# A change to a kernel

A Trainium2 kernel in Tile. Each change is traced through the code before it is run; then its result is given, and at the end why.

## The inputs

From the reference program:

~~~python
kernel_name = 'mk_adj_resnorm_d2_adj_512_b29884'
def setup_inputs(seed: int = 0):
    np.random.seed(seed)
    _w = jnp.asarray
    def _rec_inputs():
        import jax
        import jax.numpy as jnp
        _gk = jax.random.key(seed)
        x = -0.0005207 + 1.001 * jax.random.normal(jax.random.fold_in(_gk, 1), (4096, 512), jnp.float32)
        _a = jax.random.bernoulli(jax.random.fold_in(_gk, 2), 0.0078125, (4096, 4096))
        _af = _a.astype(jnp.float32)
        adj = _af
        return x, adj
    x, adj = _rec_inputs()
    def _L0_gnn_setup():
        import jax, jax.numpy as jnp
        import numpy as np
        N = 4096
        IN = 512
        D = 128
        H = 4
        SLOPE = 0.2
        NEG = -1e+30
        key = jax.random.key(seed)
        ks = jax.random.split(key, 8)
        stdv = 1.0 / np.sqrt(H * D)
        inputs = jax.random.normal(ks[0], (N, IN), jnp.float32)
        adjacency = jax.random.randint(ks[1], (N, N), 0, 2).astype(jnp.float32)
        weight = jax.random.uniform(ks[2], (IN, H * D), jnp.float32, -stdv, stdv)
        weight_u = jax.random.uniform(ks[3], (H, D, 1), jnp.float32, -1.0, 1.0)
        weight_v = jax.random.uniform(ks[4], (H, D, 1), jnp.float32, -1.0, 1.0)
        bias = jax.random.uniform(ks[5], (1, H * D), jnp.float32, -stdv, stdv)
        proj_w = jax.random.normal(ks[6], (IN, H * D), jnp.float32) * 0.02
        proj_b = jnp.zeros((H * D,), jnp.float32)
        return {'inputs': inputs, 'adjacency': adjacency, 'weight': weight, 'weight_u': weight_u, 'weight_v': weight_v, 'bias': bias, 'proj_w': proj_w, 'proj_b': proj_b}
    _L0_gnn_all = _L0_gnn_setup()
    _L0_gnn_in = {k: v for k, v in _L0_gnn_all.items() if k in ('weight', 'weight_u', 'weight_v', 'bias', 'proj_w', 'proj_b', )}
    del _L0_gnn_all
    def _L1_gnn_setup():
        import jax, jax.numpy as jnp
        import numpy as np
        N = 4096
        INPUT_DIM = 512
        KEY_DIM = 64
        OUT_DIM = 512
        N_HEADS = 8
        IDENTITY_BIAS = 0.01
        MASK_VAL = 1e+16
        def _xavier(key, shape, gain=np.sqrt(2.0)):
            std = gain * np.sqrt(2.0 / (shape[-2] + shape[-1]))
            return jax.random.normal(key, shape, dtype=jnp.float32) * np.float32(std)
        key = jax.random.key(seed)
        kx, ka, kk, kq, kv, ko = jax.random.split(key, 6)
        node_matrix = jax.random.normal(kx, (N, INPUT_DIM), dtype=jnp.float32)
        adjacency_matrix = jax.random.bernoulli(ka, 0.01, (N, N)).astype(jnp.float32)
        Wks = _xavier(kk, (N_HEADS, INPUT_DIM, KEY_DIM))
        Wqs = _xavier(kq, (N_HEADS, INPUT_DIM, KEY_DIM))
        Wvs = _xavier(kv, (N_HEADS, INPUT_DIM, KEY_DIM))
        Wo = _xavier(ko, (N_HEADS, KEY_DIM, OUT_DIM))
        return {'node_matrix': node_matrix, 'adjacency_matrix': adjacency_matrix, 'Wks': Wks, 'Wqs': Wqs, 'Wvs': Wvs, 'Wo': Wo}
    _L1_gnn_all = _L1_gnn_setup()
    _L1_gnn_in = {k: v for k, v in _L1_gnn_all.items() if k in ('Wks', 'Wqs', 'Wvs', 'Wo', )}
    del _L1_gnn_all
    return {
        "x": x,
        "adj": adj,
        "L0_gnn_weight": _L0_gnn_in["weight"],
        "L0_gnn_weight_u": _L0_gnn_in["weight_u"],
        "L0_gnn_weight_v": _L0_gnn_in["weight_v"],
        "L0_gnn_bias": _L0_gnn_in["bias"],
        "L0_gnn_proj_w": _L0_gnn_in["proj_w"],
        "L0_gnn_proj_b": _L0_gnn_in["proj_b"],
        "L1_gnn_Wks": _L1_gnn_in["Wks"],
        "L1_gnn_Wqs": _L1_gnn_in["Wqs"],
        "L1_gnn_Wvs": _L1_gnn_in["Wvs"],
        "L1_gnn_Wo": _L1_gnn_in["Wo"],
    }
~~~

## The kernel

This version passes the check below. Parts that the changes do not touch are left out, as marked.

~~~python
from contextlib import ExitStack
import concourse.bass as bass
import concourse.tile as tile
from concourse import mybir
from concourse.masks import make_identity
from concourse._compat import with_exitstack
F32 = mybir.dt.float32
BF16 = mybir.dt.bfloat16
I32 = mybir.dt.int32
F8 = mybir.dt.float8e4
AF = mybir.ActivationFunctionType
ALU = mybir.AluOpType
AX = mybir.AxisListType
DRAM = bass.MemoryType.DRAM
PSUM = bass.MemoryType.PSUM
P = 128
EPS = 1e-5
NEG = -1e30
SLOPE = 0.2
MASK_VAL = 1e16
IDENTITY_BIAS = 0.01
LOWEST = -3.0e38
F_MAX = 40.0
SUM_MIN = 1e-20
SUM_MAX = 1e30
class Later:
    def __init__(self):
        self.n = 0
        self.todo = []
    def at(self, steps, fn):
        self.todo.append((self.n + steps, fn))
    def step(self):
        self.n += 1
        due = [fn for n, fn in self.todo if n <= self.n]
        self.todo = [(n, fn) for n, fn in self.todo if n > self.n]
        for fn in due:
            fn()
    def flush(self):
        while self.todo:
            self.step()
# ... lines 41 to 57 left out
):
    nc = tc.nc
    N, D = x.shape
    H0, D0, _ = weight_u.shape
    H1, _, KD = wks.shape
    NT = N // P
    NG = NT // 4
    KC = D // P
    PW = 1024
    NP = N // PW
    BT = PW // P
    LA = 6
    HP = P // KD
    const = ctx.enter_context(tc.tile_pool(name="gconst", bufs=1))
    small = ctx.enter_context(tc.tile_pool(name="gsmall", bufs=3))
    dram = ctx.enter_context(tc.tile_pool(name="gdram", bufs=1, space=DRAM))
    ident = const.tile([P, P], F32, name="ident")
    make_identity(nc, ident)
    minus_half = const.tile([P, 1], F32, name="minus_half")
    nc.gpsimd.memset(minus_half, -0.5)
    base_d = [dram.tile([P, D], F32, name=f"base_d{i}") for i in range(NT)]
    x1_d = [dram.tile([P, D], F32, name=f"x1_d{i}") for i in range(NT)]
    q_d = [dram.tile([P, KC, 4, P], F32, name=f"q_d{g}") for g in range(NG)]
    def rows(src, g):
        return src[g * 4 * P:(g + 1) * 4 * P, :].rearrange("(t p) d -> p t d", p=P)
    def on_all_partitions(src, n):
        return bass.AP(tensor=src.tensor, offset=src.offset, ap=[[0, P], [1, n]])
    def layernorm(dst, y):
        st = small.tile([P, 6], F32, name="bn_st")
        nc.vector.bn_stats(st, y)
        mv = small.tile([P, 2], F32, name="bn_mv")
        nc.vector.bn_aggr(mv, st)
        ve = small.tile([P, 1], F32, name="bn_ve")
        nc.gpsimd.tensor_scalar(ve, mv[:, 1:2], EPS, None, op0=ALU.add)
        rs = small.tile([P, 1], F32, name="bn_rs")
        nc.gpsimd.tensor_tensor(rs, ve, minus_half, op=ALU.pow)
        nc.vector.tensor_scalar(dst, y, mv[:, 0:1], rs, op0=ALU.subtract, op1=ALU.mult)
    def transpose_group(dst, src, psum, tag):
        for c in range(KC):
            p = psum.tile([P, 4, P], F32, name=tag)
            for t in range(4):
                nc.tensor.transpose(p[:, t, :], src[:, t, c * P:(c + 1) * P], ident)
            if c % 2:
                nc.vector.tensor_copy(dst[:, c, :], p.rearrange("p t r -> p (t r)"))
            else:
                nc.scalar.activation(dst[:, c, :], p.rearrange("p t r -> p (t r)"), AF.Copy)
    def attention(heads, width, values, front, finish, ring, work, psum, copy_engine):
        pending = []
        state = {}
        def drain():
            if pending:
                pending.pop(0)()
        def products(i, h, c, k, pt):
            def go():
                o = state[i]["o"]
                for b in range(4):
                    j = c * BT + k * 4 + b
                    nc.tensor.matmul(o[:, h * width:(h + 1) * width], pt[:, b, :],
                                     values[:, j, h * width:(h + 1) * width],
                                     start=(j == 0), stop=(j == NT - 1))
                if h == heads - 1 and j == NT - 1:
                    s = state.pop(i)
                    finish(i, s["o"], s["nm"], s["sums"])
            return go
        def back(i, h, c):
            s = state[i]
            if h == 0 and c == 0:
                s["o"] = psum.tile([P, heads * width], F32, name="o_ps", bufs=1)
            z = s.pop((h, c))
            nc.scalar.activation(z, z, AF.Exp, bias=s["nm"][:, h:h + 1], scale=1.0,
                                 accum_out=s["sums"][:, h, c:c + 1])
            for k in range(BT // 4):
                p = psum.tile([P, 4, P], F32, name="t_ps", bufs=2)
# ... lines 131 to 133 left out
                pt = work.tile([P, 4, P], F32, name="pt", bufs=3)
# ... lines 135 to 141 left out
        for n in range(len(steps) + LA):
            if n < len(steps):
                i, h, c = steps[n]
                if h == 0 and c == 0:
                    state[i] = {
                        "nm": small.tile([P, heads], F32, name="nm"),
                        "sums": small.tile([P, heads, NP], F32, name="sums"),
                    }
                if c == 0:
                    mx = small.tile([P, NP], F32, name="mx")
                z = ring.tile([P, PW], F32, name="z")
# ... lines 153 to 161 left out
    def one_over_sums(sums, heads):
        total = small.tile([P, heads], F32, name="total")
        nc.vector.tensor_reduce(total, sums, AX.X, ALU.add)
        rinv = small.tile([P, heads], F32, name="rinv")
        nc.vector.reciprocal(rinv, total)
        return rinv
    with tc.tile_pool(name="l0", bufs=1) as l0:
        support = l0.tile([P, NT, D], F32, name="support")
        f1_b = l0.tile([P, H0, N], F32, name="f1_b")
        f2 = l0.tile([P, NT, H0], F32, name="f2")
        with tc.tile_pool(name="l0s", bufs=2) as sp, \
                tc.tile_pool(name="l0sp", bufs=2, space=PSUM) as ps:
            w_sb = sp.tile([P, KC, D], F32, name="w_sb", bufs=1)
            pw_sb = sp.tile([P, KC, D], F32, name="pw_sb", bufs=1)
            uv = sp.tile([P, 2, D], F32, name="uv", bufs=1)
            bb = sp.tile([P, 2, D], F32, name="bb", bufs=1)
            xs = {}
            def load_x(g):
                xs[g] = sp.tile([P, 4, D], F32, name="x_sb")
                nc.sync.dma_start(xs[g], rows(x, g))
# ... lines 182 to 189 left out
            for g in range(NG):
                if g + 1 < NG:
                    load_x(g + 1)
                xg = xs.pop(g)
                xT = sp.tile([P, KC, 4 * P], F32, name="xT")
                transpose_group(xT, xg, ps, "t_ps")
                f1 = sp.tile([P, 4, H0], F32, name="f1")
                for t in range(4):
                    i = 4 * g + t
                    s_ps = ps.tile([P, D], F32, name="s_ps")
# ... lines 200 to 202 left out
                    b_ps = ps.tile([P, D], F32, name="b_ps")
# ... lines 204 to 207 left out
                    for k, f in ((0, f1[:, t, :]), (1, f2[:, i, :])):
                        prod = sp.tile([P, H0, D0], F32, name="prod")
# ... lines 210 to 212 left out
                    base = sp.tile([P, D], F32, name="base")
# ... lines 214 to 216 left out
                for h in range(H0):
                    p = ps.tile([P, 4, P], F32, name="f_ps")
# ... lines 219 to 223 left out
        with tc.tile_pool(name="l0w", bufs=2) as wp, \
                tc.tile_pool(name="l0r", bufs=LA + 2) as ring, \
                tc.tile_pool(name="l0p", bufs=1, space=PSUM) as ps:
            adjs = {}
            bases = {}
            def load_adj(i, c):
                adjs[i, c] = wp.tile([P, PW], F32, name="adj_sb", bufs=NP + 1)
                nc.sync.dma_start(adjs[i, c], adj[i * P:(i + 1) * P, c * PW:(c + 1) * PW])
            def front0(i, h, c, z, m):
                if i == 0 and h == 0:
                    load_adj(0, c)
                if h == 1 and c == 0:
                    bases[i] = wp.tile([P, D], F32, name="y0")
# ... lines 237 to 242 left out
                pen = wp.tile([P, PW], F32, name="pen")
# ... lines 244 to 249 left out
            def finish0(i, o, nm, sums):
                rinv = one_over_sums(sums, H0)
                nc.vector.scalar_tensor_tensor(rinv, nm, -NEG, rinv, op0=ALU.not_equal,
                                               op1=ALU.mult)
                agg = wp.tile([P, H0, D0], F32, name="agg", bufs=1)
                nc.vector.tensor_mul(agg, o.rearrange("p (h d) -> p h d", h=H0),
                                     rinv[:, :, None].to_broadcast([P, H0, D0]))
                y = bases.pop(i)
                nc.vector.tensor_add(y, y, agg.rearrange("p h d -> p (h d)"))
                layernorm(y, y)
                nc.sync.dma_start(x1_d[i], y)
            attention(H0, D0, support, front0, finish0, ring, wp, ps, lambda k: "scalar")
    with tc.tile_pool(name="l1", bufs=1) as l1:
        kT = l1.tile([P, KC, N], F32, name="kT")
        v = l1.tile([P, NT, D], F32, name="v")
        wo_sb = l1.tile([P, KC, D], F32, name="wo_sb")
        nc.scalar.dma_start(wo_sb, wo.rearrange("(c a) k e -> (a k) c e", a=HP))
        with tc.tile_pool(name="l1s", bufs=2) as sp, \
                tc.tile_pool(name="l1sp", bufs=2, space=PSUM) as ps:
            w3 = {}
            for name, src in (("wk", wks), ("wv", wvs), ("wq", wqs)):
                w3[name] = sp.tile([P, KC, H1, KD], F32, name=name, bufs=1)
# ... lines 272 to 276 left out
            def load_x1(g):
                x1s[g] = sp.tile([P, 4, D], F32, name="x1_sb")
                for t in range(4):
                    nc.sync.dma_start(x1s[g][:, t, :], x1_d[4 * g + t])
            load_x1(0)
            for g in range(NG):
                if g + 1 < NG:
                    load_x1(g + 1)
                xT = sp.tile([P, KC, 4 * P], F32, name="x1T", bufs=1)
                transpose_group(xT, x1s.pop(g), ps, "t_ps")
                qg = sp.tile([P, KC, 4 * P], F32, name="q_sb", bufs=1)
                for m in range(KC):
                    k_ps = ps.tile([P, 4 * P], F32, name="k_ps")
# ... lines 290 to 293 left out
                    q_ps = ps.tile([P, 4 * P], F32, name="q_ps")
# ... lines 295 to 299 left out
                for t in range(4):
                    v_ps = ps.tile([P, D], F32, name="v_ps")
# ... lines 302 to 305 left out
        with tc.tile_pool(name="l1w", bufs=2) as wp, \
                tc.tile_pool(name="l1r", bufs=LA + 2) as ring, \
                tc.tile_pool(name="l1p", bufs=1, space=PSUM) as ps:
# ... lines 309 to 311 left out
            def load_q(i):
                qs[i] = wp.tile([P, KC, P], F32, name="qT")
                nc.sync.dma_start(qs[i], q_d[i // 4][:, :, i % 4, :])
            def load_pen(i, c):
                a = wp.tile([P, PW], F32, name="pen_sb", bufs=NP + 1)
                nc.sync.dma_start(a, adj[i * P:(i + 1) * P, c * PW:(c + 1) * PW])
                d = i * P - c * PW
                diag = 0 <= d < PW
                if diag:
                    nc.vector.tensor_tensor(a[:, d:d + P], a[:, d:d + P], ident, op=ALU.max)
                nc.gpsimd.tensor_scalar(a, a, -1.0, MASK_VAL, op0=ALU.add, op1=ALU.mult)
                if diag:
                    nc.vector.scalar_tensor_tensor(a[:, d:d + P], ident, IDENTITY_BIAS,
                                                   a[:, d:d + P], op0=ALU.mult, op1=ALU.add)
                pens[i, c] = a
            def front1(i, h, c, z, m):
                if i == 0 and h == 0:
                    if c == 0:
                        load_q(0)
                    load_pen(0, c)
                if h == 1 and c == 0:
                    x1t[i] = wp.tile([P, D], F32, name="y1")
# ... lines 334 to 337 left out
                s_ps = ps.tile([P, PW], F32, name="s_ps", bufs=2)
# ... lines 339 to 348 left out
            def finish1(i, o, nm, sums):
                rinv = one_over_sums(sums, H1)
                o_sb = wp.tile([P, H1, KD], F32, name="o_sb", bufs=1)
# ... lines 352 to 354 left out
                t_ps = ps.tile([P, KC, P], F32, name="m_ps")
                for c in range(KC):
                    nc.tensor.transpose(t_ps[:, c, :], flat[:, c * P:(c + 1) * P], ident)
                oT = wp.tile([P, KC, P], F32, name="oT", bufs=1)
                nc.vector.tensor_copy(oT, t_ps)
                y_ps = ps.tile([P, D], F32, name="m_ps")
                for c in range(KC):
                    nc.tensor.matmul(y_ps, oT[:, c, :], wo_sb[:, c, :],
                                     start=(c == 0), stop=(c == KC - 1))
                y = x1t.pop(i)
                nc.vector.tensor_add(y, y, y_ps)
                layernorm(y, y)
                nc.sync.dma_start(out[i * P:(i + 1) * P, :], y)
# ... lines 368 to 386 left out
):
    nc = tc.nc
    N, D = x.shape
    H0, D0, _ = weight_u.shape
    H1, _, KD = wks.shape
    NT = N // P
    G = 512
    NG = N // G
    GT = G // P
    KC = D // P
    HP = P // KD
    NP1 = H1 // HP
    CH = 8
    NCH = NT // CH
    W0 = D0 + 1
    W = 1024
    NW = N // W
    WT = W // P
    CJ = 4
    NCJ = NT // CJ
    BK = 3
    MS = 64
    MA = 32
    ctx.enter_context(tc.manual_schedule())
    main = ctx.enter_context(ExitStack())
    const = main.enter_context(tc.tile_pool(name="const", bufs=1))
    small = main.enter_context(tc.tile_pool(name="small", bufs=6))
    dram = main.enter_context(tc.tile_pool(name="dram", bufs=1, space=DRAM))
    ident = const.tile([P, P], F32, name="ident")
    make_identity(nc, ident)
    minus_half = const.tile([P, 1], F32, name="minus_half")
    nc.gpsimd.memset(minus_half, -0.5)
    ones = const.tile([P, KD], F32, name="ones")
    nc.gpsimd.memset(ones, 1.0)
    ident_e = const.tile([P, P], F32, name="ident_e")
    nc.vector.tensor_scalar(ident_e, ident, 1.0100501670841679, None, op0=ALU.mult)
    most = const.tile([P, NG * NP1], F32, name="most")
    total = const.tile([P, NG * NP1], F32, name="total")
    base_d = [dram.tile([P, D], F32, name=f"base_d{i}") for i in range(NT)]
    x1_d = [dram.tile([P, D], F32, name=f"x1_d{i}") for i in range(NT)]
    sup_d = [dram.tile([P, NT, W0], F32, name=f"sup_d{h}") for h in range(H0)]
    fr_d = [dram.tile([2, H0, W], F32, name=f"fr_d{w}") for w in range(NW)]
    adj_d = [[dram.tile([W, CJ * P], BF16, name=f"adj_d{w}_{c}") for c in range(NCJ)]
             for w in range(NW)]
    adjT_d = [[dram.tile([P, CJ, W], F8, name=f"adjT_d{w}_{c}") for c in range(NCJ)]
              for w in range(NW)]
    x1T_d = [dram.tile([P, KC, G], F32, name=f"x1T_d{g}") for g in range(NG)]
    k_d = [[dram.tile([P, 2, G], F32, name=f"k_d{m}_{c}") for c in range(NCH)]
           for m in range(NP1)]
    v_d = [[dram.tile([P, CH, P], F32, name=f"v_d{m}_{c}") for c in range(NCH)]
           for m in range(NP1)]
    q_d = [[dram.tile([P, G], F32, name=f"q_d{m}_{g}") for g in range(NG)]
           for m in range(NP1)]
    def on_all_partitions(src, n):
        return bass.AP(tensor=src.tensor, offset=src.offset, ap=[[0, P], [1, n]])
    def normal_factors(y):
        st = small.tile([P, 6], F32, name="bn_st")
        nc.vector.bn_stats(st, y)
        mv = small.tile([P, 2], F32, name="bn_mv")
        nc.vector.bn_aggr(mv, st)
        ve = small.tile([P, 1], F32, name="bn_ve")
        nc.gpsimd.tensor_scalar(ve, mv[:, 1:2], EPS, None, op0=ALU.add)
        rs = small.tile([P, 1], F32, name="bn_rs")
        nc.gpsimd.tensor_tensor(rs, ve, minus_half, op=ALU.pow)
        nb = small.tile([P, 1], F32, name="bn_nb")
# ... lines 452 to 454 left out
    def count_ok(count):
        ok = small.tile([P, 8], F32, name="ok")
        ends = small.tile([P, 6], F32, name="ends")
        for n, op in ((0, ALU.max), (2, ALU.min)):
            nc.vector.tensor_reduce(ends[:, 2 + n:4 + n],
                                    span[:, :, n:n + 2].rearrange("p g k -> p k g"), AX.X, op)
        nc.vector.tensor_reduce(ends[:, 0:1], total, AX.X, ALU.add)
        nc.vector.tensor_reduce(ends[:, 1:2], most, AX.X, ALU.add)
        for n, (value, limit, op) in enumerate((
                (ends[:, 2:3], F_MAX, ALU.is_le), (ends[:, 3:4], F_MAX, ALU.is_le),
                (ends[:, 4:5], -F_MAX, ALU.is_ge), (ends[:, 5:6], -F_MAX, ALU.is_ge),
                (ends[:, 0:1], SUM_MAX, ALU.is_le), (ends[:, 1:2], 1.0 / SUM_MIN, ALU.is_le))):
            nc.vector.tensor_scalar(ok[:, n:n + 1], value, limit, None, op0=op)
        all_ok = small.tile([P, 1], F32, name="all_ok")
        nc.vector.tensor_reduce(all_ok, ok[:, 0:6], AX.X, ALU.min)
        nc.tensor.matmul(count, all_ok, ones[:, 0:1], start=True, stop=True)
        nc.vector.tensor_copy(counted, count)
    def wait_by_tile(name, bufs, **kw):
        return tc.tile_pool(name=name, bufs=bufs, reuse_waits="tile", **kw)
    span = const.tile([P, NG, 4], F32, name="span")
    counted = const.tile([1, 1], I32, name="counted")
    right = main.enter_context(ExitStack())
    xp = right.enter_context(tc.tile_pool(name="xp", bufs=2, space=PSUM, side="right"))
    later = Later()
    with tc.tile_pool(name="l0", bufs=NG) as l0, \
            tc.tile_pool(name="l0t", bufs=NCJ) as adjT_p, \
            tc.tile_pool(name="l0w", bufs=2) as wp, \
            tc.tile_pool(name="op", bufs=6, space=PSUM) as op:
        LA = 3
# ... lines 484 to 488 left out
        def narrow(w, c):
            if w:
                token = small.tile([P, 1], F32, name="token")
                nc.vector.memset(token, 0.0)
                seen = small.tile([P, 1], F32, name="seen")
                nc.gpsimd.tensor_copy(seen, token)
            nc.gpsimd.dma_start(adj_d[w][c],
                                adj[w * W:(w + 1) * W, c * CJ * P:(c + 1) * CJ * P])
        def turn_in0(w, c):
            stage[w, c] = adjT_p.tile([P, CJ, W], BF16, name="stage", bufs=2)
            nc.sync.dma_start_transpose(stage[w, c], adj_d[w][c])
        def shrink(w, c, k):
            if k == 0:
                adjT[w, c] = pools[w % 2][0].tile([P, CJ, W], F8, name="adjT", bufs=NCJ)
            nc.scalar.activation(adjT[w, c][:, k, :], stage[w, c][:, k, :], AF.Copy,
                                 saturate=False)
        def keep(w, c):
            nc.sync.dma_start(adjT_d[w][c], adjT[w, c])
        def values(n, g):
            sup[n, g] = pools[n % 2][1].tile([P, GT, W0], F32, name="sup_t", bufs=NG)
            return sup[n, g]
        def load_fr(w, h):
            fr_t[w, h] = wp.tile([P, 2, W], F32, name="fr_t")
            src = fr_d[w]
            nc.sync.dma_start(
                fr_t[w, h],
                bass.AP(tensor=src.tensor, offset=src.offset + h * W,
                        ap=[[0, P], [H0 * W, 2], [1, W]]))
        def front(w, h, j):
            fr = fr_t[w, h]
            if j % 2 == 0:
                z = wp.tile([P, 2, W], F8, name="z")
# ... lines 521 to 524 left out
                az = wp.tile([P, 2, W], F8, name="az")
# ... lines 526 to 529 left out
            p = wp.tile([P, W], F32, name="p", bufs=LA + 1)
# ... lines 531 to 534 left out
        with tc.tile_pool(name="l0s", bufs=2) as sp:
            w_sb = [sp.tile([P, D], F32, name=f"w_sb{c}", bufs=1) for c in range(KC)]
            pw_sb = [sp.tile([P, D], F32, name=f"pw_sb{c}", bufs=1) for c in range(KC)]
            uv = sp.tile([P, 2, D], F32, name="uv", bufs=1)
            bb = sp.tile([P, 2, D], F32, name="bb", bufs=1)
            xs = {}
            def load_x(g):
                for t in range(GT):
                    i = g * GT + t
                    xs[i] = sp.tile([P, D], F32, name="x_sb", bufs=3 * GT)
                    nc.sync.dma_start(xs[i], x[i * P:(i + 1) * P, :])
# ... lines 546 to 555 left out
            def factors(g, s4):
                t0, t1 = g * GT, (g + 1) * GT
                a = sp.tile([P, GT, H0], F32, name="aj")
                nc.scalar.activation(a, fs[g][:, 0], AF.Exp)
                dj[g] = l0.tile([P, GT, H0], F32, name="dj")
                nc.scalar.activation(dj[g], fs[g][:, 0], AF.Exp, scale=SLOPE - 1.0)
                fr = sp.tile([P, 2, H0, GT], F32, name="fr")
# ... lines 563 to 577 left out
                def rest():
                    p = op.tile([P, G], F32, name="o_ps")[0:2 * H0 * GT, 0:P]
                    nc.tensor.transpose(p, fr.rearrange("p k h t -> p (k h t)"), ident)
                    row = sp.tile([2 * H0 * GT, P], F32, name="fr_row")
                    nc.vector.tensor_copy(row, p)
                    r0 = g * G % W
                    nc.sync.dma_start(
                        fr_d[g * G // W][:, :, r0:r0 + G].rearrange(
                            "k h (t r) -> (k h) t r", r=P), row)
# ... lines 587 to 597 left out
            def turn_x(g, c):
                if c == 0:
                    xTs[g] = sp.tile([P, KC, G], F32, name="xT")
                p = xp.tile([P, GT, P], F32, name="x_ps")
                for t in range(GT):
                    nc.tensor.transpose(p[:, t, :], xs[g * GT + t][:, c * P:(c + 1) * P], ident)
                dst = xTs[g][:, c, :]
                if c % 2:
                    nc.vector.tensor_copy(dst, p.rearrange("p t r -> p (t r)"))
                else:
                    nc.scalar.activation(dst, p.rearrange("p t r -> p (t r)"), AF.Copy)
            for c in range(KC):
                turn_x(0, c)
            for g in range(NG):
                xg = [xs[g * GT + t] for t in range(GT)]
                xT = xTs.pop(g)
                if g == 0:
                    nc.gpsimd.tensor_add(bb[:, 0, :], bb[:, 0, :], bb[:, 1, :])
                for t in range(GT):
                    nc.gpsimd.tensor_tensor(xg[t], xg[t], bb[:, 0, :], op=ALU.add)
                fs[g] = l0.tile([P, 2, GT, H0], F32, name="f")
                s4 = sp.tile([P, GT, H0, W0], F32, name="s4")
                for t in range(GT):
                    i = g * GT + t
                    if t == 1 and g + 2 < NG:
                        load_x(g + 2)
                    for fn in beside.get(i, []):
                        fn()
                    s_ps = op.tile([P, G], F32, name="o_ps")
                    for c in range(KC):
                        nc.tensor.matmul(s_ps, xT[:, c, t * P:(t + 1) * P], w_sb[c],
                                         start=(c == 0), stop=(c == KC - 1))
                    if g + 1 < NG and t == GT - 1:
                        turn_x(g + 1, t)
                    b_ps = op.tile([P, G], F32, name="o_ps")
                    for c in range(KC):
                        nc.tensor.matmul(b_ps, xT[:, c, t * P:(t + 1) * P], pw_sb[c],
                                         start=(c == 0), stop=(c == KC - 1))
                    if g + 1 < NG and t < GT - 1:
                        turn_x(g + 1, t)
                    nc.scalar.activation(s4[:, t, :, 0:D0],
                                         s_ps.rearrange("p (h d) -> p h d", h=H0), AF.Copy)
                    for k in range(2):
                        prod = sp.tile([P, H0, D0], F32, name="prod")
# ... lines 642 to 645 left out
                    base = sp.tile([P, D], F32, name="base", bufs=4)
# ... lines 647 to 652 left out
        wk = turn_p.tile([P, KC, H1, KD], F32, name="wk", bufs=1)
        xTs = {}
        def load_w(dst, src, c):
            nc.sync.dma_start(dst[:, c], src[:, c * P:(c + 1) * P, :].rearrange("h p k -> p h k"))
        def load_xT(g):
            xTs[g] = turn_p.tile([P, KC, G], F32, name="xT1")
            nc.sync.dma_start(xTs[g], x1T_d[g])
        with wait_by_tile("l0v", 2) as vp:
            pools[1] = vp, vp
            def beside_unit(w, h, j):
                n = w * H0 + h
                if j == 2 * LA and n + 1 < len(passes):
                    w1, h1 = passes[n + 1]
                    load_fr(w1, h1)
# ... lines 667 to 669 left out
                if w + 1 < NW:
                    for c in range(NCJ):
# ... lines 672 to 677 left out
                        for k in range(CJ):
                            if u == 58 + 9 * c + 4 * k // 3:
                                shrink(w + 1, c, k)
                elif u % 4 == 0 and NT <= u < NT + 4 * KC:
                    load_w(wk, wks, (u - NT) // 4)
                elif h == H0 - 1 and j in (NT // 2, NT // 2 + CJ):
                    load_xT((j - NT // 2) // CJ)
            def finish(w, h, o):
                if h == 0:
                    agg_t[w] = turn_p.tile([P, WT, H0, D0], F32, name="agg", bufs=1)
                rinv = {}
                def invert(k):
                    width = min(BK, WT - k * BK)
                    den = small.tile([P, BK], F32, name="den")
                    nc.vector.tensor_scalar(den[:, 0:width], o[k][:, 0:width, D0], 1e-30, None,
                                            op0=ALU.max)
                    rinv[k] = small.tile([P, BK], F32, name="rinv")
                    nc.vector.reciprocal(rinv[k][:, 0:width], den[:, 0:width])
                def divide(t):
                    k, b = t // BK, t % BK
                    nc.scalar.activation(agg_t[w][:, t, h, :], o[k][:, b, 0:D0], AF.Copy,
                                         scale=rinv[k][:, b:b + 1])
# ... lines 700 to 706 left out
            def add_base(w, t):
                nc.gpsimd.dma_start(agg_t[w][:, t].rearrange("p h d -> p (h d)"),
                                    base_d[w * WT + t], accum_op=ALU.add)
            def close(w, t):
                i = w * WT + t
                y = agg_t[w][:, t].rearrange("p h d -> p (h d)")
                rs, nb = normal_factors(y)
                def normalise():
                    nc.scalar.activation(y, y, AF.Identity, bias=nb, scale=rs)
                    nc.sync.dma_start(x1_d[i], y)
                later.at(6, normalise)
                later.at(8 if w + 1 < NW else 11, lambda: turn(y, i))
            def turn(y, i):
                p = xp.tile([P, KC, P], F32, name="x_ps")
                for c in range(KC):
                    nc.tensor.transpose(p[:, c, :], y[:, c * P:(c + 1) * P], ident)
                later.at(2, lambda: turned(p, i))
            def turned(p, i):
                x1T = turn_p.tile([P, KC, P], F32, name="x1T", bufs=4)
                nc.scalar.activation(x1T, p, AF.Copy)
                nc.sync.dma_start(x1T_d[i // GT][:, :, i % GT * P:(i % GT + 1) * P], x1T)
            for n, (w, h, j) in enumerate(steps):
                if n + LA < len(steps):
                    beside_unit(*steps[n + LA])
                    front(*steps[n + LA])
                if j == 0:
                    o_t[w, h] = [op.tile([P, G], F32, name="o_ps")[:, 0:BK * W0].rearrange(
                        "p (b d) -> p b d", b=BK) for _ in range((WT + BK - 1) // BK)]
                o = o_t[w, h]
                p = p_t.pop((w, h, j))
                s = sup[w * H0 + h, j // GT][:, j % GT, :]
                for t in range(WT):
                    nc.tensor.matmul(o[t // BK][:, t % BK, :], p[:, t * P:(t + 1) * P], s,
                                     start=(j == 0 and t % BK == 0), stop=(j == NT - 1),
                                     skip_group_check=True)
                if j == NT - 1:
                    finish(w, h, o_t.pop((w, h)))
                later.step()
            for _ in range(4 + WT):
                later.step()
    with wait_by_tile("l1", 1) as l1, wait_by_tile("l1a", 2) as lp, \
            wait_by_tile("l1p", 3, space=PSUM) as ps:
        wo_sb = l1.tile([P, KC, D], F32, name="wo_sb")
        nc.scalar.dma_start(wo_sb, wo.rearrange("(c a) k e -> (a k) c e", a=HP))
        kt, vt, qt, at, mdt, pt, pw, q_sum, o_t, o_sb, on_t = ({} for _ in range(11))
        def load_adjT(w, c):
            at[w, c] = lp.tile([P, CJ, W], F8, name="adjT1", bufs=NCJ + 3)
            nc.sync.dma_start(at[w, c], adjT_d[w][c])
        def mask(g, j):
            r = g * G % W
            return at[g * G // W, j // CJ][:, j % CJ, r:r + G]
        def finish_md(g, t):
            if t == 0:
                mdt[g] = lp.tile([P, GT, G], F32, name="md", bufs=1)
            nc.scalar.activation(mdt[g][:, t, :], mask(g, g * GT + t), AF.Copy)
            d = mdt[g][:, t, t * P:(t + 1) * P]
            nc.vector.tensor_tensor(d, d, ident_e, op=ALU.max)
        def load_kv(g, m, c):
            kt[g, m, c] = lp.tile([P, 2 * G], F32, name="k_sb", bufs=3)
            nc.sync.dma_start(kt[g, m, c], k_d[m][c].rearrange("p a r -> p (a r)"))
            vt[g, m, c] = lp.tile([P, CH, P], F32, name="v_sb", bufs=3)
            nc.sync.dma_start(vt[g, m, c], v_d[m][c])
        def load_q(g, m):
            qt[g, m] = lp.tile([P, G], F32, name="q_sb")
            nc.sync.dma_start(qt[g, m], q_d[m][g])
        def score(g, m, j):
            s = ps.tile([P, HP, G], F32, name="s_ps")
            a = j % CH * P
            k = kt[g, m, j // CH]
            for c in range(0, P, MS):
                for e in range(HP):
                    r = slice(e * KD, (e + 1) * KD)
                    nc.tensor.matmul(s[c:c + MS, e, :], k[r, a + c:a + c + MS],
                                     qt[g, m][r, :], start=True, stop=True)
            return s
        first = {}
        with wait_by_tile("l1s", 2) as sp:
            wq = sp.tile([P, KC, H1, KD], F32, name="wq", bufs=1)
            wv = sp.tile([P, KC, H1, KD], F32, name="wv", bufs=1)
            for dst, src in ((wq, wqs), (wv, wvs)):
                for c in range(KC):
                    load_w(dst, src, c)
            wk, wq, wv = (w.rearrange("p c h k -> p c (h k)") for w in (wk, wq, wv))
            def keys_or_queries(g, w, dst):
                for m in range(0, NP1, 2):
                    s = ps.tile([P, HP, G], F32, name="s_ps")
                    for n in range(2):
                        for c in range(KC):
                            nc.tensor.matmul(s[:, n, :], w[:, c, (m + n) * P:(m + n + 1) * P],
                                             xTs[g][:, c, :], start=(c == 0), stop=(c == KC - 1))
                    kq = sp.tile([P, HP, G], F32, name="kq")
                    if w is wk:
                        nc.vector.tensor_copy(kq, s)
                    else:
                        nc.scalar.activation(kq, s, AF.Copy, scale=float(KD) ** -0.5)
                    for n in range(2):
                        nc.sync.dma_start(dst[m + n][g // 2][:, g % 2, :] if w is wk
                                          else dst[m + n][g], kq[:, n, :])
                    later.step()
                    later.step()
            def all_values(g):
                vg = sp.tile([P, GT, D], F32, name="vg")
                for t in range(0, GT, 2):
                    at_end = g == NG - 1 and t == GT - 2
                    if at_end:
                        for n in range(3):
                            first[n] = score(0, 0, n)
                            nc.scalar.activation(first[n], first[n], AF.Exp)
                        v2 = [xp.tile([P, GT, P], F32, name="x_ps").rearrange("p t r -> p (t r)")
                              for _ in range(2)]
                    else:
                        v2 = ps.tile([P, HP, G], F32, name="s_ps")
                        v2 = [v2[:, n, :] for n in range(2)]
                    for n in range(2):
                        for c in range(KC):
                            nc.tensor.matmul(v2[n], xTs[g][:, c, (t + n) * P:(t + n + 1) * P],
                                             wv[:, c, :], start=(c == 0), stop=(c == KC - 1))
                    nc.scalar.activation(vg[:, t, :], v2[0], AF.Copy)
                    if at_end:
                        nc.scalar.activation(vg[:, t + 1, :], v2[1], AF.Copy)
                    else:
                        nc.vector.tensor_copy(vg[:, t + 1, :], v2[1])
                    later.step()
                    later.step()
                for m in range(NP1):
                    nc.sync.dma_start(v_d[m][g // 2][:, g % 2 * GT:(g % 2 + 1) * GT, :],
                                      vg[:, :, m * P:(m + 1) * P])
            keys_or_queries(0, wk, k_d)
            keys_or_queries(1, wk, k_d)
            for g in range(NG):
                if g and g + 1 < NG:
                    load_xT(g + 1)
                if g == NG - 3:
                    load_adjT(0, 0)
                    load_adjT(0, 1)
                    load_q(0, 0)
                    load_kv(0, 0, 0)
                if g == NG - 2:
                    for c in range(2, NCJ):
                        load_adjT(0, c)
                if g == NG - 1:
                    for t in range(GT):
                        finish_md(0, t)
                if g > 1:
                    keys_or_queries(g, wk, k_d)
                keys_or_queries(g, wq, q_d)
                all_values(g)
                xTs.pop(g)
            later.flush()
        right.close()
        with wait_by_tile("l1w", 2) as wp, wait_by_tile("l1o", 1, space=PSUM) as op:
            NB = 3
            later = Later()
            pairs = [(g, m) for g in range(NG) for m in range(NP1)]
            units = [(g, m, j) for g, m in pairs for j in range(NT)]
            index = {u: n for n, u in enumerate(units)}
            def loads(u):
                n = index[u]
                g, m, j = u
                if j % CH == 0:
                    if n + CH < len(units):
                        g1, m1, j1 = units[n + CH]
                        if j1 == 0:
                            load_q(g1, m1)
                        load_kv(g1, m1, j1 // CH)
                if m == NP1 - 1 and (g + 1) * G % W == 0 and g + 1 < NG and j % CJ == 0:
                    for c in ((0, 1) if j == 0 else (j // CJ + 1,) if j // CJ + 1 < NCJ else ()):
                        load_adjT((g + 1) * G // W, c)
                if m == 0 and g and j // GT == g - 1:
                    finish_md(g, j % GT)
            def scores(g, m, j):
                loads((g, m, j))
                return first[index[g, m, j]] if index[g, m, j] in first else score(g, m, j)
            def weigh(g, m, j, s):
                if index[g, m, j] not in first:
                    nc.scalar.activation(s, s, AF.Exp)
                p = wp.tile([P, HP, G], F32, name="p1", bufs=18)
                keep = mdt[g][:, j % GT, :] if j // GT == g else mask(g, j)
                nc.vector.tensor_tensor(p, s, keep[:, None, :].to_broadcast([P, HP, G]),
                                        op=ALU.mult)
                pt[g, m, j] = pw[g, m, j] = p
            def kind(g, m, i):
                if i == 0:
                    return None
                if i % 4 == 3 or (g, m) == pairs[-1] and i >= NT // 2 - 4:
                    return nc.vector
                return nc.gpsimd
            def add_up(g, m, j):
                if j % 2 == 0:
                    return
                a, b = pt.pop((g, m, j - 1)), pt.pop((g, m, j))
                who = kind(g, m, j // 2)
                def first():
                    q_sum[g, m] = wp.tile([P, HP, G], F32, name="q_sum")
                    nc.gpsimd.tensor_tensor(q_sum[g, m], a, b, op=ALU.add)
                def join():
                    if who is nc.vector:
                        nc.vector.tensor_tensor(a, a, b, op=ALU.add)
                    else:
                        nc.gpsimd.dma_start(a, b, accum_op=ALU.add)
                def add():
                    q = q_sum[g, m]
                    nc.gpsimd.tensor_tensor(q, q, a, op=ALU.add)
                if who is None:
                    later.at(1, first)
                    return
                later.at(2, join)
                if (g, m, j) == units[-1]:
                    last_sum.append(a)
                else:
                    later.at(3 if who is nc.vector else 5, add)
            last_sum = []
            def products(g, m, j):
                if j == 0:
                    o_t[g, m] = op.tile([P, 2, G], F32, name="o1_ps")
                o = o_t[g, m]
                p = pw.pop((g, m, j))
                v = vt[g, m, j // CH]
                for n in range(2):
                    r = slice(n * MS, (n + 1) * MS)
                    for e in range(HP):
                        c = slice(e * KD, (e + 1) * KD)
                        nc.tensor.matmul(o[c, n, :], v[r, j % CH, c], p[r, e, :],
                                         start=(j == 0), stop=(j == NT - 1))
            def all_sums(qs, s):
                for n, q in enumerate(qs):
                    for c in range(0, P, MA):
                        nc.tensor.matmul(s[c:c + MA, :], ones[:, 0:MA], q[:, c // KD, :],
                                         start=(n == 0), stop=(n == len(qs) - 1))
            def divide(g, m, s):
                if m == 0:
                    on_t[g] = wp.tile([P, NP1, G], F32, name="on")
                n = index[g, m, 0] // NT
                den = wp.tile([P, G], F32, name="den1", bufs=1)
                nc.scalar.activation(den, s, AF.Copy, accum_out=total[:, n:n + 1])
                r = wp.tile([P, G], F32, name="r1", bufs=1)
                def invert(t):
                    a = slice(t * P, (t + 1) * P)
                    nc.vector.reciprocal(r[:, a], den[:, a])
                def rest():
                    nc.scalar.activation(den, r, AF.Copy, accum_out=most[:, n:n + 1])
                    nc.gpsimd.tensor_tensor(on_t[g][:, m, :], o_sb.pop((g, m)), r, op=ALU.mult)
                for t in range(GT):
                    later.at(1 + t, lambda t=t: invert(t))
                later.at(GT + 2, rest)
            def divide_at_once(g, m, s):
                n = index[g, m, 0] // NT
                r = wp.tile([P, G], F32, name="r1", bufs=1)
                o = o_sb.pop((g, m))
                for t in range(GT):
                    a = slice(t * P, (t + 1) * P)
                    nc.vector.reciprocal(r[:, a], s[:, a])
                    nc.vector.tensor_tensor(on_t[g][:, m, a], o[:, a], r[:, a], op=ALU.mult)
                for src, sums in ((s, total), (r, most)):
                    den = wp.tile([P, G], F32, name="den1", bufs=1)
                    nc.scalar.activation(den, src, AF.Copy, accum_out=sums[:, n:n + 1])
            def project(g, t, s, ms=range(NP1)):
                for m in ms:
                    nc.tensor.matmul(s, on_t[g][:, m, t * P:(t + 1) * P], wo_sb[:, m, :],
                                     start=(m == 0), stop=(m == NP1 - 1))
            def load_y(g, t):
                y_t[g, t] = wp.tile([P, D], F32, name="y1", bufs=5)
                nc.sync.dma_start(y_t[g, t], x1_d[g * GT + t])
            def close1(g, t, s, wait=4):
                i = g * GT + t
                y = y_t.pop((g, t))
                nc.vector.tensor_tensor(y, y, s, op=ALU.add)
                rs, nb = normal_factors(y)
                def normalise():
                    nc.scalar.activation(y, y, AF.Identity, bias=nb, scale=rs)
                    nc.sync.dma_start(out[i * P:(i + 1) * P, :], y)
                later.at(wait, normalise)
            per_pair = [list(range(j, min(j + NB, NT))) for j in range(0, NT, NB)]
            n_short = 6
            ends = [NB * n - (n > n_short) for n in range(len(per_pair) + 1)]
            last_pair = [list(range(a, b)) for a, b in zip(ends, ends[1:])]
            tiles = [(g, t) for g in range(NG) for t in range(GT)]
            last, y_t = [], {}
            def step(batch, extra_sum, extra_tile, wait=4):
                got = [scores(*u) for u in batch]
                if extra_tile and extra_tile not in y_t:
                    load_y(*extra_tile)
                if extra_sum or extra_tile:
                    extra = ps.tile([P, HP, G], F32, name="s_ps")
                if extra_sum:
                    all_sums([q_sum.pop(extra_sum)], extra[:, 0, :])
                if extra_tile:
                    project(*extra_tile, extra[:, 1, :])
                for u, su in zip(batch, got):
                    weigh(*u, su)
                if extra_tile:
                    close1(*extra_tile, extra[:, 1, :], wait)
                if extra_sum:
                    divide(*extra_sum, extra[:, 0, :])
                for u in batch:
                    add_up(*u)
                for g, m, j in last:
                    products(g, m, j)
                for g, m, j in last:
                    if j == NT - 1:
                        o_sb[g, m] = wp.tile([P, G], F32, name="o_sb")
                        o = o_t.pop((g, m))
                        nc.scalar.activation(o_sb[g, m], o[:, 0, :], AF.Copy)
                        nc.vector.tensor_tensor(o_sb[g, m], o_sb[g, m], o[:, 1, :], op=ALU.add)
                last[:] = batch
                later.step()
            for n, (g, m) in enumerate(pairs):
                for js in per_pair if n + 1 < len(pairs) else last_pair:
                    whole = len(js) == NB
                    step([(g, m, j) for j in js],
                         None if whole or n < 1 else pairs[n - 1],
                         None if whole or n < NP1 + 1 else tiles[n - NP1 - 1])
            for t in tiles[-5:]:
                load_y(*t)
            step([], None, None)
            later.step()
            step([], None, tiles[-5], 2)
            y_ps = ps.tile([P, HP, G], F32, name="s_ps")
            den_ps = ps.tile([P, HP, G], F32, name="s_ps")
            o_ps = op.tile([P, 2, G], F32, name="o1_ps")
            y_ps = [y_ps[:, 0, :], y_ps[:, 1, :], o_ps[:, 0, :], o_ps[:, 1, :]]
            project(*tiles[-4], y_ps[0], range(NP1 - 1))
            all_sums([q_sum.pop(pairs[-1]), last_sum[0]], den_ps[:, 0, :])
            for n in range(1, GT):
                project(*tiles[n - GT], y_ps[n], range(NP1 - 1))
            divide_at_once(*pairs[-1], den_ps[:, 0, :])
            for n in range(GT):
                project(*tiles[n - GT], y_ps[n], [NP1 - 1])
            for n in range(GT):
                close1(*tiles[n - GT], y_ps[n], 1)
                if n == 0:
                    count_ok(den_ps[0:1, 1, 0:1])
                later.step()
            later.flush()
    number = nc.values_load(counted[0:1, 0:1], min_val=0, max_val=P)
    main.close()
    with tc.If(number < P):
        general_layers(tc, x, adj, weight, weight_u, weight_v, bias, proj_w, proj_b, wks, wqs,
                       wvs, wo, out)
_INS = ['x', 'adj', 'L0_gnn_weight', 'L0_gnn_weight_u', 'L0_gnn_weight_v', 'L0_gnn_bias',
        'L0_gnn_proj_w', 'L0_gnn_proj_b', 'L1_gnn_Wks', 'L1_gnn_Wqs', 'L1_gnn_Wvs', 'L1_gnn_Wo']
_OUTS = [((4096, 512), 'float32')]
def kernel(**inputs):
    import numpy as _np
    import concourse.bacc as _bacc
    import concourse.tile as _tile
    from concourse import mybir as _mybir
    from concourse.bass_utils import run_bass_kernel_spmd as _run
    nc = _bacc.Bacc("TRN2", target_bir_lowering=False, num_devices=1)
    arrays, args = {}, []
    for name in _INS:
        a = _np.ascontiguousarray(inputs[name])
        arrays[f"in_{name}_dram"] = a
        args.append(nc.dram_tensor(f"in_{name}_dram", a.shape, _mybir.dt.from_np(a.dtype), kind="ExternalInput").ap())
    for i, (shape, dtype) in enumerate(_OUTS):
        dt = _mybir.dt.from_np(_np.dtype(dtype))
        args.append(nc.dram_tensor(f"out_{i}_dram", shape, dt, kind="ExternalOutput").ap())
    with _tile.TileContext(nc) as tc:
        tile_gat_then_masked_attention(tc, *args)
    r = _run(nc, [arrays], core_ids=[0])
    got = tuple(r.results[0][f"out_{i}_dram"] for i in range(len(_OUTS)))
    return got[0]
~~~

## The check

Each version is built for the chip and then run in the instruction-level simulator with its race detector on. The run must end, and the outputs must be finite and agree with the reference within bounds. A version can fail by a data race, a semaphore race, a deadlock, NaN or inf, wrong values, a read of memory that it has not written, or a refusal by the build. The simulator fills memory that was never written with NaN and refuses most reads of bytes that still belong to an earlier tile. Tile gives a tile its slot at its first write; tiles of one tag take their slots in the order in which the code first writes them, while other ready work may be reordered; a deadlock over slots is found when the kernel is built. The race detector takes semaphore waits and drains, with what follows from them, as order. Queue order serves between TensorE's matmuls and transposes, except in the row-tile case below; on another engine it does not order a compute instruction's write after an earlier compute instruction's read, whatever the distance. It also counts as data races, when nothing orders them, two engines on one PSUM bank and 32-partition quadrant, reads included; two matmuls from different row tiles of one tiling mode into one bank and quadrant; and two Pool instructions in which different Q7 cores both read or both write the same 16 partitions, the cores being counted from each operand's start partition. A wait on an engine's compute instruction covers its earlier compute instructions. Most reads of SBUF or PSUM bytes last written under another tensor's name are refused, padding included.

## Change 1, to the kernel above

~~~diff
--- before.py
+++ after.py
@@ -911,7 +911,7 @@
                     later.at(1, first)
                     return
                 later.at(2, join)
-                if (g, m, j) == units[-1]:
+                if (g, m) == pairs[-1] and j // 2 >= NT // 2 - 3:
                     last_sum.append(a)
                 else:
                     later.at(3 if who is nc.vector else 5, add)
@@ -977,7 +977,7 @@
                     nc.sync.dma_start(out[i * P:(i + 1) * P, :], y)
                 later.at(wait, normalise)
             per_pair = [list(range(j, min(j + NB, NT))) for j in range(0, NT, NB)]
-            n_short = 6
+            n_short = 5
             ends = [NB * n - (n > n_short) for n in range(len(per_pair) + 1)]
             last_pair = [list(range(a, b)) for a, b in zip(ends, ends[1:])]
             tiles = [(g, t) for g in range(NG) for t in range(GT)]
@@ -1026,15 +1026,14 @@
             o_ps = op.tile([P, 2, G], F32, name="o1_ps")
             y_ps = [y_ps[:, 0, :], y_ps[:, 1, :], o_ps[:, 0, :], o_ps[:, 1, :]]
             project(*tiles[-4], y_ps[0], range(NP1 - 1))
-            all_sums([q_sum.pop(pairs[-1]), last_sum[0]], den_ps[:, 0, :])
-            for n in range(1, GT):
-                project(*tiles[n - GT], y_ps[n], range(NP1 - 1))
+            all_sums([q_sum.pop(pairs[-1])] + last_sum, den_ps[:, 0, :])
             divide_at_once(*pairs[-1], den_ps[:, 0, :])
             for n in range(GT):
+                if n + 1 < GT:
+                    project(*tiles[n + 1 - GT], y_ps[n + 1], range(NP1 - 1))
                 project(*tiles[n - GT], y_ps[n], [NP1 - 1])
-            for n in range(GT):
                 close1(*tiles[n - GT], y_ps[n], 1)
-                if n == 0:
+                if n == 1:
                     count_ok(den_ps[0:1, 1, 0:1])
                 later.step()
             later.flush()
~~~

### Trace

1. Hunks in order.
 - `add_up`: for the last pair, key (7,3), the sums with `j // 2 >= 13` go to `last_sum` instead of an `add` into `q_sum`. Tag `p1` (18 slots) and list `last_sum`.
 - `n_short` 6 → 5: batch bounds of the last pair, so the step that carries `divide` of pair 30 and tile 26. Tags `den1`, `r1`, `q_sum`, `s_ps`, `y1`.
 - Tail: `all_sums` takes `q_sum` plus all of `last_sum`. The partial `project` calls for `y_ps[1..3]` move after `divide_at_once` and into the loop. `close1` joins that loop, and `count_ok` runs at n == 1. PSUM: two `s_ps` tiles and one `o1_ps` tile, two banks each.

2. Batches of the last pair. `ends = [3n - (n > 5)]` gives 0,3,6,9,12,15,17,20,23,26,29,32. That is eleven batches: index 5 is {15,16}, index 9 is {26,27,28}, index 10 is {29,30,31}. Every j is covered once, and `len(js) == NB` fails only at index 5, so `extra_sum = pairs[30]` and `extra_tile = tiles[26]` are issued exactly once.

3. Is `q_sum[pairs[30]]` complete before `q_sum.pop` at index 5? In pair 30, j = 29 lies in step 9 and its `add` is `later.at(5, ...)`, emitted at the end of step 13, which is index 2 of the last pair. j = 31 lies in step 10 with kind vector (15 % 4 == 3), so `at(3)` runs at the end of index 1. Both precede index 5, so no closure looks up a popped key.

4. Do `den1` and `r1` (bufs=1) collide? `divide` of pair 29 is called in step 10 of pair 30, and its `rest` is `later.at(GT + 2, rest)`, six steps: end of steps 10, then indices 0,1,2,3,4. So `rest`, which reads `r` and writes `den`, is emitted at the end of index 4. The new `den` is written in index 5. That leaves one step boundary and no slack: an `n_short` of 4 would have overlapped, 5 does not. `r1` is first written by `invert(0)` at the end of index 5, later still.

5. `rest` of pair 30 now lands at the end of index 10 (5 + 5), before `step([], None, None)`. Its `o_sb.pop` finds the entry made in index 0, when `last` held j = 31 of pair 30. It writes `on_t[7][:, 2, :]`, which `project(..., range(NP1 - 1))` reads in the tail, after it in program order. The `r1` and `den1` of `divide_at_once` also come after it.

6. Tile 26 is (6,2). `on_t[6]` was finished by pair 27's `rest`, long before. `load_y` for it takes one of five `y1` slots. With wait 4 its `normalise` and store are emitted at the end of index 8, so the five `load_y(*t)` calls afterwards reuse slots whose last readers are already in the program.

7. The two-unit batch at index 5 takes two `s_ps` slots plus `extra`, three in all, equal to the pool. Index 6 takes three after `weigh`, `close1` and `divide` of index 5 have been emitted. j = 16 is still in index 5, so `loads` fetches chunk 3 there as before. That chunk takes the slot of chunk 0, whose last product (j = 7, batch 2) is emitted in index 3.

8. `p1` slots: do the longer-held tiles starve an allocation? The held ones are j = 26, 28, 30. No `p1` is made after j = 31, so none of their slots is wanted again. The nearer question is whether a slot is free, counted by distance 18:
 - index 10 writes j = 29..31, 18 units after 11..13. Pair (12,13): j = 13 in batch 4, gpsimd kind, `add` at 5 steps, end of index 8.
 - index 9 writes 26..28, 18 units after 8..10. j = 9 and j = 11 lie in batch 3, adds at the end of index 7.
 - index 7 writes 20..22, 18 units after 2..4. j = 3 and 5 lie in batch 1, adds at the end of index 5.
 - index 5 writes j = 15 and 16, 18 units after j = 29 and 30 of pair 30, added by the end of index 2 and 1.
 Each release is emitted before the write that needs it.

9. Do the joins of `last_sum` precede `all_sums`? j = 27 is in batch 9; `later.at(2, join)` runs at the end of index 10. j = 29 and 31 are in batch 10; join at the end of `step([], None, None)`. All use `nc.vector`, since `i >= NT // 2 - 4`. Of the remaining adds, i = 10 (j = 21, batch 7, gpsimd) comes at the end of the step after index 10, and i = 12 (j = 25, batch 8, vector) at the end of index 10. So `q_sum` holds i = 0..12 and the list holds 13, 14, 15. Sixteen pair sums, each counted once.

10. `all_sums` with four operands: for each `c` in 0,32,64,96, `start=(n == 0)`, `stop=(n == 3)`, K = 128, one bank, one quadrant each. The PSUM page of the Trainium skill gives the zero region as bank × written quadrants, so a start at c = 32 leaves quadrant 0's running sum alone. All four lie in one row tile, only the column tile differs. The fp32 `a` tiles are [P, 2, 512] like `q_sum`, so `q[:, c // KD, :]` is legal.

11. Tail groups. Program order is now partial y0, sums, divide, then at n: partial y(n+1), last term of y(n), close. The accumulating call with `[NP1 - 1]` has `start=False` and follows its own partial, always in its own bank: y0 and y1 are banks 0 and 1 of one `s_ps` tile, y2 and y3 of `o1_ps`. Could opening y1 clear y0's bits? No, 512 fp32 fill a bank and the clear stays within it. At n = 3 the guard `n + 1 < GT` stops the index.

12. Bank conflict: `close1(n)` has VectorE read y(n) while TensorE may write y(n+1) or y(n+2), always another bank. `count_ok` writes `den_ps[0:1, 1, 0:1]`, bank 1 of `den_ps`, while ScalarE reads only bank 0. These are disjoint banks, and same-bank access is serialised by the tracked dependencies. `o_ps` needs the former `o1_ps` released: its readers are in `step([], None, None)`, before.

13. `count_ok` at n == 1 reads `total` and `most`. Column 30 is written by index 10 and column 31 in `divide_at_once`, both earlier. `all_ok` precedes its matmul, and `nc.values_load` still follows the copy to `counted`. `span` is untouched.

14. `y_t` for tiles -4..-1 is loaded before the tail. `normalise` with wait 1 is emitted by the `later.step()` of its iteration. Six `small` slots cover the few live statistics. No wait goes backwards in program order, so the in-order queues form no cycle. `normal_factors` is partly left out, but its callers keep their form.

15. Forecast: no fault follows from the printed lines. The riskiest new access is the `den1`/`r1` reuse at index 5, closed by `later.at(GT + 2, rest)` ending at index 4. Next is reading `last_sum`, closed by `later.at(2, join)`. The version is expected to pass.

Verdict before the run: it passes the check (chance of passing: 91 in 100).

### Result

The version passed the check. It also gave the right result on a Trainium2 chip.

## Why change 1 passed

A near version deadlocked:

~~~text
DeadlockException: Deadlock detected!
Tile den1_25163 (needed by I-25164, InstActivation from kernel.py::941) is waiting for a slot of tag 'den1' (without tag= or offset=, a tile's tag is its name) of pool 'l1w' (bufs=1); all of that tag's slots are held by den1_24937.
Tile s_ps_25198 (needed by I-25199, InstMatmult from kernel.py::779) is waiting for a slot of tag 's_ps' (without tag= or offset=, a tile's tag is its name) of pool 'l1p' (bufs=3); all of that tag's slots are held by s_ps_25136, s_ps_25184, s_ps_25189.
If the tiles on a line above must be live at the same time, raise bufs= for their tag or give some of them another tag.
[cut]
~~~

From that version to this one:

~~~diff
--- before.py
+++ after.py
@@ -978,5 +978,5 @@
                 later.at(wait, normalise)
             per_pair = [list(range(j, min(j + NB, NT))) for j in range(0, NT, NB)]
-            n_short = 4
+            n_short = 5
             ends = [NB * n - (n > n_short) for n in range(len(per_pair) + 1)]
             last_pair = [list(range(a, b)) for a, b in zip(ends, ends[1:])]
~~~

The change moves the short batch of the last pair one step earlier, from index 6 to index 5, and that batch calls `divide` for pair 30. `den1` has one slot (`bufs=1`). Pair 29's `divide` runs in step 10 of pair 30 and leaves its `rest` to `later.at(GT + 2, rest)`, with GT = 4. Six `later.step()` calls follow: the one that ends step 10, then those of indices 0 to 4. `rest` still writes the old `den`, so it must be emitted before the new `den` is first written. With `n_short = 5` the new write falls in index 5, one step after.

With `n_short = 4` the short batch is index 4. Its `step` calls `divide` before the `later.step()` that emits the old `rest`, so the new tile waits for a slot whose holder has a use still to come in the program. The message says this: `den1_25163` waits, and the only slot is held by `den1_24937`. The waiting `s_ps_25198` with all three slots held is likely a consequence, since `extra` feeds that stuck activation.

The rule comes from the message and the code: a tag's slot must be free before the next tile's first write, and under `tc.manual_schedule()` the emission order evidently decides it.

The trace in hindsight. The forecast was right, and for the right cause. Step 4 decided it: it counted `rest` to the end of index 4 and stated that "an `n_short` of 4 would have overlapped, 5 does not", which is the near version's deadlock on `den1`. The batch bounds, the `p1` reuse over 18 slots, the three `last_sum` entries (13, 14, 15) and the join times recount the same. Step 14 leans on the partly left-out `normal_factors`, and its claim that the queues form no cycle was asserted broadly; the pass settles both for this build. The chip result also settles the doubts on the four-operand `all_sums` group and the interleaved `project` calls for these inputs.

To carry over. When a change moves a batch earlier in a kernel with deferred callbacks, count the `later.step()` calls from the previous tile's last deferred use to the new tile's first write, for every tag with one slot; under `tc.manual_schedule()`, where one engine issues both, the use must be emitted before that write.
